# A change to a kernel

A Trainium2 kernel in raw Bass. Each change is traced through the code before it is run; then its result is given, and at the end why.

## The inputs

From the reference program:

~~~python
kernel_name = 'mk_gnn_ffn_d4_gnn_r32_be2b57'
~~~

The reference program's inputs, by name, type and shape:

~~~text
x: float32 [625, 768]
src: int32 [20000]
dst: int32 [20000]
L0_gnn_W1s: float32 [768, 768]
L0_gnn_b1s: float32 [768]
L0_gnn_W1d: float32 [768, 768]
L0_gnn_b1d: float32 [768]
L0_gnn_attn1: float32 [8, 96]
L0_gnn_ln1_w: float32 [768]
L0_gnn_ln1_b: float32 [768]
L0_gnn_Wos: float32 [768, 768]
L0_gnn_bos: float32 [768]
L0_gnn_Wod: float32 [768, 768]
L0_gnn_bod: float32 [768]
L0_gnn_attno: float32 [1, 768]
L0_gnn_lno_w: float32 [768]
L0_gnn_lno_b: float32 [768]
L0_ffn_router_w: float32 [768, 8]
L0_ffn_router_b: float32 [8]
L0_ffn_w1: float32 [8, 768, 3072]
L0_ffn_b1: float32 [8, 3072]
L0_ffn_w2: float32 [8, 3072, 768]
L0_ffn_b2: float32 [8, 768]
L1_gnn_W1: float32 [1024, 768]
L1_gnn_att_src1: float32 [8, 128]
L1_gnn_att_dst1: float32 [8, 128]
L1_gnn_b1: float32 [1024]
L1_gnn_W2: float32 [768, 1024]
L1_gnn_att_src2: float32 [1, 768]
L1_gnn_att_dst2: float32 [1, 768]
L1_gnn_b2: float32 [768]
L1_ffn_w_in: float32 [128, 768]
L1_ffn_g_in: float32 [768]
L1_ffn_w_out: float32 [768, 64]
L1_ffn_g_out: float32 [64]
L2_gnn_W: float32 [768, 768]
L2_gnn_b: float32 [768]
L2_ffn_gate_w: float32 [768, 6]
L2_ffn_gate_b: float32 [6]
L2_ffn_w1: float32 [6, 768, 96]
L2_ffn_b1: float32 [6, 96]
L2_ffn_w2: float32 [6, 96, 768]
L2_ffn_b2: float32 [6, 768]
L3_gnn_W1: float32 [768, 768]
L3_gnn_a_src1: float32 [4, 192]
L3_gnn_a_dst1: float32 [4, 192]
L3_gnn_b1: float32 [768]
L3_gnn_W2: float32 [768, 768]
L3_gnn_a_src2: float32 [4, 192]
L3_gnn_a_dst2: float32 [4, 192]
L3_gnn_b2: float32 [768]
L3_ffn_router_w: float32 [8, 768]
L3_ffn_router_b: float32 [8]
L3_ffn_expert_w: float32 [8, 768, 768]
L3_ffn_expert_b: float32 [8, 768]
~~~

## The kernel

This version passes the check below. Parts that the changes do not touch are left out, as marked.

~~~python
from contextlib import ExitStack
import numpy as np
import concourse.bass as bass
from concourse import mybir
F32 = mybir.dt.float32
BF16 = mybir.dt.bfloat16
F16 = mybir.dt.float16
F32R = mybir.dt.float32r
I32 = mybir.dt.int32
U32 = mybir.dt.uint32
ACT = mybir.ActivationFunctionType
ALU = mybir.AluOpType
AX_X = mybir.AxisListType.X
P = 128
SPLIT = 112
N = 625
R = 125
T = N // R
D = 768
KD = D // P
E = 20000
ET = -(-E // P)
EU = 12
# ... lines 24 to 26 left out
ES = (E + NQ * (P - 1)) // P
EW = -(-ES // 4) * 4
HB = D // 2
# ... lines 30 to 32 left out
FC = 2
NG = FF // (P * FC)
G1 = KD * FC * P + FC
G2 = FC * D
TU = 256
# ... lines 38 to 41 left out
TURN = (6, 7, 0)
NP = (T - 1) * R + P
G3 = KD // 2 * D
HALF = 313
HALVES = ((0, HALF), (HALF, N))
# ... lines 47 to 52 stand in the diff
    for c in range(T):
        a, end = c * N, (c + 1) * N
        while a < end:
# ... lines 56 to 68 left out
LINEARS = [
    (6, 768, 0), (6, 768, 0), (6, 768, 1), (6, 768, 1),
    (6, 1024, 3), (8, 768, 4), (6, 768, 6),
    (6, 768, 8), (6, 768, 9),
]
TR_CHUNKS = [6, 6, 6, 6, 8, 6, 6, 6, 6, 6, 6]
# ... lines 75 to 83 stand in the diff
        return T * (i - 1) + 2 * t + 2
    return T * i + t + 1
def unit_place(n):
# ... lines 87 to 91 left out
def build(nc, ins, out):
    ctx = ExitStack()
    with ctx:
        def sb(name, shape, dt=F32):
            return ctx.enter_context(nc.sbuf_tensor(name, shape, dt))
        def sem(name):
            return ctx.enter_context(nc.semaphore(name))
        def wait(eng, s, value):
            if isinstance(value, int) and value <= 0:
                return
            eng.wait_ge(s, value)
# ... lines 103 to 107 left out
        with ExitStack() as early:
            w1s = early.enter_context(nc.sbuf_tensor("w1s", [P, 2, 2, G2], F32R))
# ... lines 110 to 118 left out
            early.enter_context(nc.sbuf_tensor("between", [P, 2 * 6144 - 2 * T * GW - 3584 - 6 * P], F32))
            large_rows = early.enter_context(nc.sbuf_tensor("large_rows", [P, 2, T, GW], F32R))
            small_rows = early.enter_context(nc.sbuf_tensor("small_rows", [P, 2, T, 1024], F32R))
        WB = sb("WB", [P, 2 * 6144])
        O = sb("O", [P, T, 1024])
        F = sb("F", [P, T, 1024])
        PB = sb("PB", [P, 3840])
        X = sb("X", [R, T, D])
        XN = sb("XN", [P, T, D])
        XT = sb("XT", [P, 8, N])
        C = sb("C", [P, T, N])
        NEG = sb("NEG", [P, T, N])
        W = sb("W", [P, 4, N])
        PT = sb("PT", [P, 2, T, R])
# ... lines 133 to 137 left out
        ident = sb("ident", [P, P])
        AT = sb("AT", [8, T, R])
        iota8 = sb("iota8", [P, 8])
        stats = sb("stats", [R, T, 2, 6])
        mv = sb("mv", [R, T, 2])
        var = sb("var", [R, T])
        rstd = sb("rstd", [R, T])
# ... lines 145 to 152 left out
        degv = sb("degv", [R, T])
# ... lines 154 to 166 left out
        ones = sb("ones", [P, P])
        bs = sb("bs", [P, 16, T])
        ws = sb("ws", [P, 8])
        iotaU = sb("iotaU", [P, NU + 1])
        before = sb("before", [R, R])
# ... lines 172 to 185 left out
        XTz = XT[:, :, :].rearrange("p k n -> p (k n)")
        iota = XTz[:, 6 * N:7 * N]
        iota16 = XTz[:, 7 * N:7 * N + P // 2].bitcast(F16)
        earlier = XTz[:, 4688:4688 + P]
# ... lines 190 to 216 left out
        ltile = WB[0:R, 0:10000].rearrange("p (u n h) -> p u n h", u=2, h=8)
        ltile1 = WB[0:R, 0:T * N].rearrange("p (t n) -> p t n", t=T)
        blank = NEG[:, :, :].rearrange("p t n -> p (t n)")[:, 0:D * 2]
        wlin = [WB[:, at:at + 6144 if n in (4, 5) else at + 4608]
                for n, at in enumerate((7680, 0, 7680, 0, 0, 6144, 6144, 7680, 0))]
# ... lines 222 to 228 stand in the diff
        uw1 = [XN[:, :, :].rearrange("p t d -> p (t d)")[:, G1 * u:G1 * (u + 1)] for u in range(2)]
        uw2 = [PB[:, G2 * u:G2 * (u + 1)] for u in range(2)]
        ysmall = XTz[0:P // 2, 0:D].rearrange("p (h d) -> p h d", h=2)
        picked = [PB[:, 0:T * D].rearrange("p (t d) -> p t d", t=T), O[:, :, 0:D]]
        def mask(of=None):
            return (of or NEG)[0:R, :, :].rearrange("p t n -> p (t n)")
        def par(slot, width, w=None):
            return PB[0:R, slot * width:slot * width + (w or width)]
        PS = ctx.enter_context(nc.psum_tensor("PS", [P, 8, 512], F32))
        PSz = PS[:, :, :].rearrange("p b n -> p (b n)")
# ... lines 239 to 271 left out
        s_var = sem("variances_ready")
        s_rstd = sem("rstds_ready")
        s_mom = sem("row_variances_ready")
        s_root = sem("row_rstds_ready")
        s_rows = sem("rows_ready")
        s_trp = sem("transposed_in_psum")
        s_trc = sem("transposed_copied")
# ... lines 279 to 357 left out
        s_xl = sem("features_split")
        s_bw = sem("bit_weights_loaded")
        s_bclr = sem("bit_sums_cleared")
# ... lines 361 to 371 stand in the diff
        s_badd = sem("bit_output_added")
        s_sec = sem("section_done")
        s_store = sem("output_stored")
        block = ctx.enter_context(nc.Block())
        PARAMS = [
# ... lines 377 to 393 left out
        def _(sp):
            def in_two(out, rows, sem):
                for a, b in ((0, SPLIT), (SPLIT, R)):
                    sp.dma_start(out(a, b), rows(a, b)).then_inc(sem, 16)
            def params(g):
                wait(sp, s_pfree, g)
                width, names = PARAMS[g]
                for k, name in enumerate(names):
                    n = ins[name].shape[1]
                    sp.dma_start(PB[:, k * width:k * width + n], ins[name].to_broadcast([P, n]))\
                      .then_inc(s_par, 16)
# ... lines 405 to 531 left out
            sp.dma_start(WB[:, 0:768], ins["L1_ffn_w_in"]).then_inc(s_bw, 16)
            sp.dma_start(WB[0:64, 768:1536], ins["L1_ffn_w_out"]).then_inc(s_bw, 16)
# ... lines 534 to 540 left out
            sp.dma_start(WB[:, 0:3456], ins["L2_ffn_w1"]).then_inc(s_m2w, 16)
            sp.dma_start(WB[0:96, 3456:3462], ins["L2_ffn_b1"]).then_inc(s_m2w, 16)
# ... lines 543 to 557 left out
            sp.wait_ge(s_sec, 8)
            rows = out.rearrange("(t p) d -> p t d", p=R)
            in_two(lambda a, b: rows[a:b], lambda a, b: X[a:b], s_store)
# ... lines 561 to 576 stand in the diff
            def place_onehots():
                pool.wait_ge(s_place, 1)
# ... lines 579 to 627 left out
            for k in range(2):
                for t in range(T):
                    pool.indirect_dma_start(
                        out=slot_rows, out_offset=bass.IndirectOffsetOnAxis(ap=slots[:, k, t:t + 1], axis=0),
                        in_=XN[0:R, t, :], in_offset=None).then_inc(s_scr, 16)
# ... lines 633 to 647 left out
            for t in range(T):
                for k in range(2):
# ... lines 650 to 656 stand in the diff
            def bucket_offsets():
                pe.wait_ge(s_rowt, 1)
                pe.wait_ge(s_trc, 2 * T)
                pe.matmul(PS[:, 0, 0:NQ], earlier, in_bucket, start=True, stop=True)
                pe.matmul(PS[:, 0, 32:32 + NQ], ones[:], in_bucket, start=True, stop=True).then_inc(s_roff, 1)
            def move_edges(a, b):
                pe.wait_ge(s_trc, 2 * T)
# ... lines 664 to 668 left out
            def turn_targets():
                pe.wait_ge(s_sorted, 1)
                for k in range(2):
                    pe.transpose(PS[:, 1, k * P:(k + 1) * P], idf[:, 1 - k, 0:P], ident[:])
                    tr = pe.transpose(PS[0:ES - P, 1, (2 + k) * P:(3 + k) * P], idf[:, 1 - k, P:ES], ident[:])
                tr.then_inc(s_idt, 1)
# ... lines 675 to 680 left out
            def node_rows(out, i, cd, cs, a, b, first=True):
                for side, c in ((0, cs), (1, cd)):
                    for part in (large, little):
                        mm = pe.matmul(out, ohT[i % 3][:, (1 - side) * P:(2 - side) * P],
# ... lines 685 to 717 left out
            def second_edges():
# ... lines 719 to 721 left out
                for i in range(ES):
# ... lines 723 to 727 left out
                        pe.wait_ge(s_hd, ES + i - 3)
                    node_rows(zw[i % 4][:, 0, 0:HB], i, cd, cs, 0, HB)
# ... lines 730 to 753 stand in the diff
                        wait(pe, s_line, g - 3)
                        for k in range(kc):
                            mm = pe.matmul(PS[0:R, 4 + g % 4, 0:hw], XT[:, k, t * R:(t + 1) * R],
                                           w[:, k, half * hw:(half + 1) * hw], start=(k == 0), stop=(k == kc - 1))
                        mm.then_inc(s_linp, 1)
                    if between:
                        between(t)
            def attend(n):
# ... lines 762 to 769 left out
                def broadcast(head):
                    wait(pe, s_v, gat + T * head)
                    for a, b in ((0, 512), (512, N)):
                        mm = pe.matmul(PSz[0:R, a:b], ident[0:h, head:head + 1].to_broadcast([h, R]),
                                       AT[0:h].rearrange("h t n -> h (t n)")[:, a:b], start=True, stop=True)
                    mm.then_inc(s_bc, 1)
                def turn(s):
                    t = place(s)[1]
                    if kind == "average":
                        src = C[0:R, t, :]
                    else:
                        pe.wait_ge(s_e, soft + s + 1)
                        src = W[0:R, s % 4, :]
                    wait(pe, s_pt, every + s - 1)
                    for b in range(T):
                        tr = pe.transpose(PSz[0:R, 1024 * (1 + s % 2) + b * P:1024 * (1 + s % 2) + b * P + R],
                                          src[:, b * R:(b + 1) * R], ident[0:R, 0:R])
                    tr.then_inc(s_tp, 1)
                def sum_up(s):
# ... lines 789 to 792 left out
                    for half in range(2 if wide else 1):
                        cw = c // 2 if wide else c
                        col = head * c + half * cw
                        bank = 6 + (half if wide else s % 2)
                        for b in range(T):
                            mm = pe.matmul(PS[0:R, bank, 0:cw], PT[0:R, s % 2, b, :],
# ... lines 799 to 858 left out
                def turn(u, b):
                    if b == 0:
                        pe.wait_ge(s_ux, u * 16 + 16)
                    if b == 2:
                        wait(pe, s_ha, u * (NG * FC) - 1)
                    for k in range(2):
                        for s in range(SU):
                            tr = pe.transpose(PS[:, TURN[b], k * TU + s * P:k * TU + (s + 1) * P],
                                              urows[:, s, (2 * b + k) * P:(2 * b + k + 1) * P], ident[:])
                    tr.then_inc(s_ut, 1)
# ... lines 869 to 941 left out
            def mixture1():
                w1 = WB[:, 0:3456].rearrange("p (e k f) -> p e k f", e=6, k=KD)
# ... lines 944 to 946 left out
                for e in range(6):
                    for hf, (a, b) in enumerate(HALVES):
                        q = 2 * e + hf
                        wait(pe, s_mg, q - 3)
                        for k in range(KD):
                            mm = pe.matmul(PS[0:96, q % 4, 0:b - a], w1[:, e, k, :], XT[:, k, a:b],
                                           start=(k == 0), stop=(k == KD - 1))
                        mm.then_inc(s_ma, 1)
# ... lines 955 to 958 left out
            def mixture2():
                def two_experts(j):
                    for u in range(2):
                        pe.wait_ge(s_l3, j * 4 + 2 * u + 2)
                        for t in range(T):
                            d = u * T + t
                            wait(pe, s_md, MB3 + d + j * (2 * T) - 1)
                            for half in range(2):
                                for k in range(KD):
                                    for n, (a, b) in enumerate(((0, 0), (0, 1), (1, 0))):
                                        col = k % 3 * D + half * 384
                                        mm = pe.matmul(PS[:, 4 + 2 * ((MB3 + d) % 2) + half, 0:384],
                                                       XT2[:, a, k, t * R:t * R + P],
                                                       w3s[:, 2 * u + k // 3, b, col:col + 384],
                                                       start=(k == 0 and n == 0), stop=(k == KD - 1 and n == 2))
                            mm.then_inc(s_mb, 1)
                pe.wait_ge(s_xl, 1)
# ... lines 976 to 1003 stand in the diff
            linear(0, lambda t: bucket_offsets() if t == 1 else move_edges(NB * (t - 2), NB * (t - 1)) if t else None)
            linear(1, lambda t: move_edges(NB * (T + t - 2), NB * (T + t - 1)))
# ... lines 1006 to 1008 left out
            attend(0)
            transpose_rows(1, XN)
# ... lines 1011 to 1013 left out
            attend(1)
            pe.wait_ge(s_const, 48)
            transpose_rows(2, XN)
            route(0, 2)
            ranks()
            pe.wait_ge(s_slots, 1)
# ... lines 1020 to 1045 stand in the diff
            mix_bias(2)
            pe.wait_ge(s_mixd, 3 * T)
            mixture2()
        @block.scalar
        def _(act):
            def transpose_rows(n):
                per = TR_CHUNKS[n] // 2
                for t in range(T):
                    for half in range(2):
                        g = 2 * T * n + 2 * t + half
                        act.wait_ge(s_trp, g + 1)
                        act.copy(XT[:, half * per:(half + 1) * per, t * R:(t + 1) * R],
                                 PS[:, g % 4, 0:per * R].rearrange("p (k n) -> p k n", k=per)).then_inc(s_trc, 1)
            def round_table(g, side, tiles):
                for k, t in tiles:
# ... lines 1061 to 1063 left out
                    act.copy(large[side][:, t, :], (F, O)[side][0:R, t, 0:GW]).then_inc(s_hi, 1)
# ... lines 1065 to 1067 left out
            def turned_targets():
                act.wait_ge(s_idt, 1)
                act.copy(idT[:, 0, :], PS[:, 1, 0:2 * P])
                act.copy(idT[0:ES - P, 1, :], PS[0:ES - P, 1, 2 * P:4 * P]).then_inc(s_idc, 1)
            def edge_parts(g):
# ... lines 1073 to 1081 left out
                def turned_onehot(i):
                    act.wait_ge(s_tg, ES * g + i + 1)
                    wait(act, s_zp, ES * g + i - 2)
                    act.activation(ohT[i % 3], tgap[i % 2][0:R], ACT.Relu, bias=ones[0:R, 0:1],
                                   scale=-1.0).then_inc(s_tt, 1)
# ... lines 1087 to 1113 left out
            def attend(n):
                h, kind = HEADS[n]["h"], HEADS[n]["kind"]
                soft = units_before(n, ("table", "gat"))
                every = units_before(n, ("table", "gat", "average"))
                gats = sum(s["kind"] == "gat" for s in HEADS[:n])
                heads = sum(s["h"] for s in HEADS[:n] if s["kind"] == "gat")
                units = T * h
                place = unit_place(n)
                if kind == "gat":
                    act.wait_ge(s_astp, gats + 1)
                    act.copy(AT[0:h], PSz[0:h, 0:T * P].rearrange("h (t n) -> h t n", t=T)[:, :, 0:R])\
                       .then_inc(s_ast, 1)
                for s in range(units + 2):
                    if kind == "gat" and s < units:
                        head, t = place(s)
                        act.wait_ge(s_bc, heads + head + 1)
                        wait(act, s_tp, every + s - 3)
                        act.activation(W[0:R, s % 4, :], PSz[0:R, 0:N], ACT.Identity, scale=-1.0,
                                       bias=a_d[:, t, head:head + 1]).then_inc(s_v, 1)
                    if kind != "average" and 1 <= s <= units:
                        v = s - 1
                        act.wait_ge(s_lm, soft + v + 1)
                        act.activation(W[0:R, v % 4, :], W[0:R, v % 4, :], ACT.Exp,
                                       bias=mn[:, v % 4:v % 4 + 1], scale=-1.0,
                                       accum_out=den[:, v % 4:v % 4 + 1]).then_inc(s_e, 1)
                    if s >= 2:
                        v = s - 2
                        act.wait_ge(s_tp, every + v + 1)
                        wait(act, s_op, every + v - 1)
                        act.copy(PT[0:R, v % 2],
                                 PSz[0:R, 1024 * (1 + v % 2):1024 * (1 + v % 2) + T * P]
                                 .rearrange("p (b n) -> p b n", b=T)[:, :, 0:R]).then_inc(s_pt, 1)
                    if n == 1 and s >= h + 3 and (s - 3) % h == 0:
                        elu_exp(n, (s - 3) // h - 1)
                for t in {0: range(T), 1: [T - 2, T - 1]}.get(n, []):
                    elu_exp(n, t)
# ... lines 1150 to 1225 left out
            def mixture1():
                hT = Oz[0:96, 0:2 * N].rearrange("p (u n) -> p u n", u=2)
                act.wait_ge(s_m2w, 48)
                for e in range(6):
                    wait(act, s_mb, T * (e - 1))
                    for hf, (a, b) in enumerate(HALVES):
                        q = 2 * e + hf
                        act.wait_ge(s_ma, q + 1)
                        act.activation(hT[:, e % 2, a:b], PS[0:96, q % 4, 0:b - a], ACT.Gelu,
                                       bias=WB[0:96, 3456 + e:3457 + e]).then_inc(s_mg, 1)
            def mixture2():
                def round_expert(e, u):
                    wait(act, s_mb, MB3 + (e - 1) * T)
                    for half in range(2):
                        act.wait_ge(s_m3w[half], e * 16 + 16)
                        act.copy(w3s[:, 2 * u + half, 0, :], uw3[half]).then_inc(s_h3, 1)
                act.wait_ge(s_sec, 7)
                act.wait_ge(s_trc, 2 * T * 11)
                act.copy(XT2[:, 0, :, 0:N], XT[:, 0:KD, :]).then_inc(s_xh, 1)
                for e in range(2):
                    for half in range(2):
                        act.wait_ge(s_m3w[half], e * 16 + 16)
                        act.copy(w3s[:, 2 * e + half, 0, :], uw3[half]).then_inc(s_h3, 1)
                for u in range(2):
                    round_expert(2 + u, u)
# ... lines 1251 to 1270 stand in the diff
            round_tables(0)
            turned_targets()
            for g in range(2):
# ... lines 1274 to 1279 left out
                attend(g)
            transpose_rows(2)
            route(0)
            mix_bias(0)
            mixture0()
# ... lines 1285 to 1290 stand in the diff
            log_counts(1)
            attend(4)
            transpose_rows(7)
# ... lines 1294 to 1305 left out
        def _(dve):
            linked = [0]
            def link(ins):
                linked[0] += 1
                ins.then_inc(s_link, 1)
                dve.wait_ge(s_link, linked[0])
            def params(g):
                if g == 4:
                    dve.wait_ge(s_bw, 16 * (2 + len(PARAMS[4][1])))
                else:
                    dve.wait_ge(s_par, 16 * par_total[g + 1])
# ... lines 1317 to 1328 stand in the diff
                    moments(t, src)
                for t in range(T):
                    if not measured and t + ahead < T:
                        moments(t + ahead, src)
                    dve.wait_ge(s_root, root_count(n, t))
                    if w is None:
                        ins = dve.tensor_scalar(rows(t, dst), rows(t, src), mv[:, t, 0:1], rstd[:, t:t + 1],
                                                ALU.subtract, ALU.mult)
                    else:
                        link(dve.scalar_tensor_tensor(out=rows(t, dst), in0=rows(t, src), scalar=mv[:, t, 0:1],
                                                      in1=w, op0=ALU.subtract, op1=ALU.mult))
                        ins = dve.scalar_tensor_tensor(out=rows(t, dst), in0=rows(t, dst), scalar=rstd[:, t:t + 1],
                                                       in1=b, op0=ALU.mult, op1=ALU.add)
                    if tr is not None:
                        ins.then_inc(s_rows, 1)
                if tr is None:
                    link(ins)
# ... lines 1346 to 1543 left out
            def attend(n, onto_x=False, settled=None):
# ... lines 1545 to 1550 left out
                def front(s):
# ... lines 1552 to 1554 left out
                    if kind == "gat":
                        dve.wait_ge(s_v, gat + s + 1)
                        link(dve.scalar_tensor_tensor(out=w, in0=w, scalar=0.2, in1=w, op0=ALU.mult, op1=ALU.min))
                        src = w
                    else:
                        wait(dve, s_tp, every + s - 3)
                        if n == 0:
                            dve.wait_ge(s_lt[t % 2], 32 * (t // 2 + 1))
                            src = ltile[:, t % 2, :, head]
                        else:
                            dve.wait_ge(s_lt[1], 32 * 3)
                            src = ltile1[:, t, :]
                    dve.tensor_tensor_reduce(out=w, in0=src, in1=NEG[0:R, t, :], scale=1.0, scalar=-NEGBIG / 10,
                                             op0=ALU.add, op1=ALU.min, accum_out=mn[:, r:r + 1]).then_inc(s_lm, 1)
                def back(s):
# ... lines 1570 to 1572 left out
                    dve.reciprocal(rden[:, s % 8:s % 8 + 1], rden[:, s % 8:s % 8 + 1]).then_inc(s_p, 1)
                def evacuate(s):
                    head, t = place(s)
                    dve.wait_ge(s_op, every + s + 1)
                    if kind == "average":
                        scale = dinv[:, t:t + 1]
                    else:
                        dve.wait_ge(s_p, soft + s + 1)
                        scale = rden[:, s % 8:s % 8 + 1]
                    to = X if onto_x else O
# ... lines 1583 to 1586 left out
                    if onto_x:
                        dve.scalar_tensor_tensor(out=o, in0=i, scalar=scale, in1=o, op0=ALU.mult, op1=ALU.add)\
# ... lines 1589 to 1595 stand in the diff
                    if kind != "average" and s < units:
                        front(s)
                    if kind != "average" and 1 <= s <= units:
                        back(s - 1)
                    if s >= 3:
                        evacuate(s - 3)
                        if settled:
# ... lines 1603 to 1605 left out
            def negative_part(g, t):
                dve.tensor_scalar(par(t % 2, D), rows(t, O), 0.0, None, ALU.min).then_inc(s_neg, 1)
# ... lines 1608 to 1614 left out
            def graph_norm(g, t):
                dve.wait_ge(s_root, root_count(1 + g, t))
# ... lines 1617 to 1620 left out
                if g == 0:
                    ins.then_inc(s_rows, 1)
# ... lines 1623 to 1626 left out
            def normal_rows(n, t):
                dve.wait_ge(s_root, root_count(n, t))
                dve.tensor_scalar(rows(t, XN), X[:, t, :], mv[:, t, 0:1], rstd[:, t:t + 1],
                                  ALU.subtract, ALU.mult).then_inc(s_rows, 1)
# ... lines 1631 to 1884 left out
            def mixture2():
                def split_expert(e, u):
                    for half in range(2):
                        dve.wait_ge(s_h3, e * 2 + half + 1)
                        dve.tensor_tensor(w3s[:, 2 * u + half, 1, :], uw3[half], w3s[:, 2 * u + half, 0, :].bitcast(F32),
                                          ALU.subtract).then_inc(s_l3, 1)
# ... lines 1891 to 1897 left out
                for k in range(KD):
                    ins = dve.tensor_scalar(XT2[:, 0, k, N:NP], ident[:, 0:NP - N], 0.0, None, ALU.mult)
                    ins = dve.tensor_scalar(XT2[:, 1, k, N:NP], ident[:, 0:NP - N], 0.0, None, ALU.mult)
                dve.wait_ge(s_xh, 1)
                dve.tensor_tensor(XT2[:, 1, :, 0:N], XT[:, 0:KD, :], XT2[:, 0, :, 0:N].bitcast(F32), ALU.subtract)\
                   .then_inc(s_xl, 1)
                for e in range(2):
                    split_expert(e, e)
                two_experts(0)
# ... lines 1907 to 1984 stand in the diff
                announce(s_sec)
            dve.memset(mhalf[:], -0.5).then_inc(s_mh, 1)
            dve.memset(ones[:], 1.0)
            dve.wait_ge(s_x, 32)
            layer_norm(0, X, XN, tr=0)
# ... lines 1990 to 1998 left out
            for g in range(2):
# ... lines 2000 to 2012 left out
                if g == 0:
                    first_last()
                    dve.wait_ge(s_rows, 2 * T)
# ... lines 2016 to 2026 left out
            params(2)
            attention_terms(4, 1024, 8)
            attend(2)
            bias_relu(1024, 2)
            dve.wait_ge(s_rows, 5 * T)
# ... lines 2032 to 2052 stand in the diff
            bias_to_x(0)
            mask_start()
            attend(4, onto_x=True)
            announce(s_pfree)
            section_end()
            layer_norm(10, X, XN, tr=7, measured=True)
# ... lines 2059 to 2069 left out
            dve.wait_ge(s_rows, 10 * T)
# ... lines 2071 to 2116 left out
    w1 = a["L0_ffn_w1"].reshape(8, KD, P, NG, FC * P).transpose(0, 3, 2, 1, 4).reshape(8 * NG, P, -1)
# ... lines 2118 to 2142 left out
~~~

## The check

Each version is built for the chip and then run in the instruction-level simulator with its race detector on. The run must end, and the outputs must be finite and agree with the reference within bounds. A version can fail by a data race, a semaphore race, a deadlock, NaN or inf, wrong values, a read of memory that it has not written, or a refusal by the build. The simulator fills memory that was never written with NaN and refuses most reads of bytes that still belong to an earlier tile. The race detector takes semaphore waits and drains, with what follows from them, as order. Queue order serves between TensorE's matmuls and transposes, except in the row-tile case below; on another engine it does not order a compute instruction's write after an earlier compute instruction's read, whatever the distance. It also counts as data races, when nothing orders them, two engines on one PSUM bank and 32-partition quadrant, reads included; two matmuls from different row tiles of one tiling mode into one bank and quadrant; and two Pool instructions in which different Q7 cores both read or both write the same 16 partitions, the cores being counted from each operand's start partition. A wait on an engine's compute instruction covers its earlier compute instructions. Most reads of SBUF or PSUM bytes last written under another tensor's name are refused, padding included.

## Change 1, to the kernel above

~~~diff
--- before.py
+++ after.py
@@ -47,6 +47,7 @@
 NEGBIG = -1.0e30
 TINY = 1.0e-16
 LN_EPS = 1.0e-5
+RMS_EPS = 1.0e-6
 ROUND = 12582912.0
 def count_segments():
     out = []
@@ -75,9 +76,10 @@
 LINEARS_DONE = [2, 4, 5, 6, 7, 8, 9]
 MB3 = 6 * T
 ROOTS = 13
-NOT_NORMS = (6, 7, 9)
+WHOLE = (9, 7)
+NORMS = [n for n in range(ROOTS) if n not in (6,) + WHOLE]
 def root_count(n, t):
-    i = [k for k in range(ROOTS) if k not in NOT_NORMS].index(n)
+    i = NORMS.index(n)
     if n == 2:
         return T * i + 2 * t + 1
     if n == 3:
@@ -222,7 +224,12 @@
         TMP = W[:, :, :].rearrange("p a b -> p (a b)")[0:R, 0:1024]
         TMP2 = W[:, :, :].rearrange("p a b -> p (a b)")[0:R, 1024:2048]
         uw3 = [C[:, :, :].rearrange("p t n -> p (t n)")[:, 0:G3], NEG[:, :, :].rearrange("p t n -> p (t n)")[:, 0:G3]]
-        hidT = WB[0:64, 3072:3072 + N].rearrange("p (t n) -> p t n", t=T)
+        bit_q = [WB[0:R, 1536 + HB * t:1536 + HB * (t + 1)].bitcast(BF16) for t in range(T)]
+        hidT = WB[0:64, 3456:3456 + (N + 1) // 2].bitcast(BF16)[:, 0:N].rearrange("p (t n) -> p t n", t=T)
+        bit_w1 = WB[:, 3776:3776 + HB].bitcast(BF16)
+        bit_w2 = WB[0:64, 4160:4160 + HB].bitcast(BF16)
+        ident16 = WB[:, 4544:4544 + P // 2].bitcast(BF16)
+        XT16 = XTz[:, 0:KD * N // 2].bitcast(BF16).rearrange("p (k n) -> p k n", k=KD)
         uout = Fz[:, 256:256 + SU * D].rearrange("p (s d) -> p s d", s=SU)
         urows = Fz[:, 256 + SU * D:256 + 2 * SU * D].rearrange("p (s d) -> p s d", s=SU)
         hid = Fz[:, 256 + 2 * SU * D:256 + 2 * SU * D + 2 * FC * TU].rearrange("p (u n) -> p u n", u=2)
@@ -361,11 +368,8 @@
         s_babs = sem("bit_weight_sums_ready")
         s_bpe = sem("bit_products_ready")
         s_bwq = sem("bit_weights_rounded")
-        s_by = sem("bit_rows_normalised")
-        s_bya = sem("bit_rows_absolute")
         s_bh = sem("bit_hidden_ready")
         s_bsil = sem("bit_silu_ready")
-        s_by2 = sem("bit_hidden_normalised")
         s_bq2 = sem("bit_hidden_rounded")
         s_bqt = sem("bit_hidden_transposed")
         s_bout = sem("bit_output_in_psum")
@@ -561,16 +565,15 @@
             sp.wait_ge(s_store, 32)
         @block.gpsimd
         def _(pool):
-            norms = [n for n in range(ROOTS) if n not in NOT_NORMS]
             def root(n, t):
                 pool.wait_ge(s_mom, root_count(n, t))
                 pool.tensor_tensor(rstd[:, t:t + 1], var[:, t:t + 1], mhalf[:, t:t + 1], ALU.pow).then_inc(s_root, 1)
             def rsqrt(n):
-                if n in norms:
+                if n in NORMS:
                     for t in range(T):
                         root(n, t)
                 else:
-                    pool.wait_ge(s_var, NOT_NORMS.index(n) + 1)
+                    pool.wait_ge(s_var, WHOLE.index(n) + 1)
                     pool.tensor_tensor(degr[:] if n == 9 else rstd[:], degv[:] if n == 9 else var[:], mhalf[:], ALU.pow)\
                         .then_inc(s_rstd, 1)
             LAG = 6
@@ -650,7 +653,7 @@
                     pool.indirect_dma_start(
                         out=picked[k][0:R, t, :], out_offset=None, in_=slot_outs,
                         in_offset=bass.IndirectOffsetOnAxis(ap=slots[:, k, t:t + 1], axis=0)).then_inc(s_gat[t], 16)
-            for n in range(4, ROOTS):
+            for n in (4, 9, 5, 7, 8, 10, 11, 12):
                 rsqrt(n)
         @block.tensor
         def _(pe):
@@ -730,24 +733,30 @@
                     if i % 4 == 1 and i // 4 + 1 < EW // 4:
                         then = blocks_of(i // 4 + 1)
                     node_rows(zw[i % 4][:, 1, 0:GW - HB], i, cd, cs, HB, GW).then_inc(s_zp, 1)
+            def transpose_tile(n, src, t):
+                per = TR_CHUNKS[n] // 2
+                pe.wait_ge(s_rows, T * n + t + 1)
+                for half in range(2):
+                    g = 2 * T * n + 2 * t + half
+                    wait(pe, s_trc, g - 3)
+                    for k in range(per):
+                        kk = half * per + k
+                        tr = pe.transpose(PS[:, g % 4, k * R:(k + 1) * R],
+                                          src[0:R, t, kk * P:(kk + 1) * P], ident[0:R, 0:R])
+                    tr.then_inc(s_trp, 1)
             def transpose_rows(n, src):
-                per = TR_CHUNKS[n] // 2
-                for t in range(T):
-                    pe.wait_ge(s_rows, T * n + t + 1)
-                    for half in range(2):
-                        g = 2 * T * n + 2 * t + half
-                        wait(pe, s_trc, g - 3)
-                        for k in range(per):
-                            kk = half * per + k
-                            tr = pe.transpose(PS[:, g % 4, k * R:(k + 1) * R],
-                                              src[0:R, t, kk * P:(kk + 1) * P], ident[0:R, 0:R])
-                        tr.then_inc(s_trp, 1)
-            def linear(n, between=None):
+                for t in range(T):
+                    transpose_tile(n, src, t)
+            def linear(n, between=None, src=None):
                 kc, width, m = LINEARS[n]
+                if src is not None:
+                    transpose_tile(m, src, 0)
                 w = wlin[n][:, 0:kc * width].rearrange("p (k c) -> p k c", k=kc)
                 hw = width // 2
                 pe.wait_ge(s_wl[n % 2], 16 * (n // 2 + 1))
                 for t in range(T):
+                    if src is not None and t + 1 < T:
+                        transpose_tile(m, src, t + 1)
                     pe.wait_ge(s_trc, 2 * T * m + 2 * t + 2)
                     for half in range(2):
                         g = 2 * T * n + 2 * t + half
@@ -976,28 +985,43 @@
                 two_experts(0)
                 with pe.Fori(1, 4) as j:
                     two_experts(j)
+            def bit_weight_sums():
+                pe.wait_ge(s_trc, 2 * T * 5)
+                pe.wait_ge(s_babs, 1)
+                pe.matmul(PS[:, 3, 200:202], ones[:], ws[:, 0:2], start=True, stop=True).then_inc(s_bpe, 1)
             def bit_layer():
-                w1 = WB[:, 0:768].rearrange("p (k o) -> p k o", k=KD)
-                pe.wait_ge(s_babs, 1)
-                pe.matmul(PS[:, 4, 0:2], ones[:], ws[:, 0:2], start=True, stop=True).then_inc(s_bpe, 1)
-                transpose_rows(5, O)
+                w1 = bit_w1.rearrange("p (k o) -> p k o", k=KD)
+                def turn(t):
+                    pe.wait_ge(s_rows, T * 5 + t + 1)
+                    for half in range(2):
+                        g = 2 * T * 5 + 2 * t + half
+                        wait(pe, s_trc, g - 3)
+                        for k in range(KD // 2):
+                            kk = half * (KD // 2) + k
+                            mm = pe.matmul(PS[:, g % 4, k * R:(k + 1) * R], bit_q[t][:, kk * P:(kk + 1) * P],
+                                           ident16[0:R, 0:R], start=True, stop=True)
+                        mm.then_inc(s_trp, 1)
+                turn(0)
                 pe.wait_ge(s_bwq, 1)
                 for t in range(T):
+                    if t + 1 < T:
+                        turn(t + 1)
                     pe.wait_ge(s_trc, 2 * T * 5 + 2 * t + 2)
                     for k in range(KD):
-                        mm = pe.matmul(PS[0:R, 5 + t // 3, (t % 3) * P:(t % 3 + 1) * P],
-                                       XT[:, k, t * R:(t + 1) * R], w1[:, k, :], start=(k == 0), stop=(k == KD - 1))
+                        mm = pe.matmul(PSz[0:R, 5 * 512 + t * P:5 * 512 + (t + 1) * P],
+                                       XT16[:, k, t * R:(t + 1) * R], w1[:, k, :], start=(k == 0), stop=(k == KD - 1))
                 mm.then_inc(s_bpe, 1)
                 pe.wait_ge(s_bq2, 1)
                 for t in range(T):
-                    tr = pe.transpose(PSz[0:64, t * P:t * P + R], O[0:R, t, 0:64], ident[0:R, 0:R])
-                tr.then_inc(s_bpe, 1)
+                    mm = pe.matmul(PSz[0:64, t * P:t * P + R], O[0:R, t, 320:352].bitcast(BF16), ident16[0:R, 0:R],
+                                   start=True, stop=True)
+                mm.then_inc(s_bpe, 1)
                 pe.wait_ge(s_bqt, 1)
                 for t in range(T):
                     wait(pe, s_badd, t - 1)
                     for half in range(2):
-                        mm = pe.matmul(PS[0:R, 4 * (t % 2) + 2 + half, 0:384], hidT[:, t, :],
-                                       WB[0:64, 768 + half * 384:768 + (half + 1) * 384], start=True, stop=True)
+                        mm = pe.matmul(PS[0:R, 4 + 2 * (t % 2) + half, 0:384], hidT[:, t, :],
+                                       bit_w2[:, half * 384:(half + 1) * 384], start=True, stop=True)
                     mm.then_inc(s_bout, 1)
             pe.wait_ge(s_idx, 48)
             transpose_rows(0, XN)
@@ -1020,26 +1044,21 @@
             mix_bias(0)
             pe.wait_ge(s_mixd, T)
             mixture0()
-            transpose_rows(3, XN)
-            linear(4)
+            linear(4, src=XN)
             attend(2)
-            transpose_rows(4, O)
-            linear(5)
+            linear(5, lambda t: bit_weight_sums() if t == T - 1 else None, src=O)
             attend(3)
             bit_layer()
-            transpose_rows(6, XN)
-            linear(6)
+            linear(6, src=XN)
             attend(4)
             transpose_rows(7, XN)
             route(1, 7)
             mix_bias(1)
             pe.wait_ge(s_mixd, 2 * T)
             mixture1()
-            transpose_rows(8, XN)
-            linear(7)
+            linear(7, src=XN)
             attend(5)
-            transpose_rows(9, O)
-            linear(8)
+            linear(8, src=O)
             attend(6)
             transpose_rows(10, XN)
             route(2, 10)
@@ -1251,20 +1270,22 @@
                 with act.Fori(2, 4) as j:
                     for u in range(2):
                         round_expert(j * 2 + u, u)
+            def bit_weight_sums():
+                act.wait_ge(s_bw, 16 * (2 + len(PARAMS[4][1])))
+                act.copy(ident16, ident[:])
+                act.wait_ge(s_bclr, 1)
+                act.activation(WB[:, 4608:5376], WB[:, 0:768], ACT.Abs, accum_out=ws[:, 0:1])
+                act.activation(WB[0:64, 5376:6144], WB[0:64, 768:1536], ACT.Abs, accum_out=ws[0:64, 1:2])\
+                   .then_inc(s_babs, 1)
             def bit_layer():
-                act.wait_ge(s_bw, 16 * (2 + len(PARAMS[4][1])))
-                act.wait_ge(s_bclr, 1)
-                act.activation(WB[:, 1536:2304], WB[:, 0:768], ACT.Abs, accum_out=ws[:, 0:1])
-                act.activation(WB[0:64, 2304:3072], WB[0:64, 768:1536], ACT.Abs, accum_out=ws[0:64, 1:2])\
-                   .then_inc(s_babs, 1)
-                for t in range(T):
-                    act.wait_ge(s_by, t + 1)
-                    act.activation(F[0:R, t, 0:D], O[0:R, t, 0:D], ACT.Abs).then_inc(s_bya, 1)
-                transpose_rows(5)
+                for t in range(T):
+                    for half in range(2):
+                        g = 2 * T * 5 + 2 * t + half
+                        act.wait_ge(s_trp, g + 1)
+                        act.copy(XT16[:, half * KD // 2:(half + 1) * KD // 2, t * R:(t + 1) * R],
+                                 PS[:, g % 4, 0:KD // 2 * R].rearrange("p (k n) -> p k n", k=KD // 2)).then_inc(s_trc, 1)
                 act.wait_ge(s_bh, 1)
                 act.activation(F[0:R, 0:T, 0:64], O[0:R, 0:T, 192:256], ACT.Silu).then_inc(s_bsil, 1)
-                act.wait_ge(s_by2, 1)
-                act.activation(F[0:R, 0:T, 512:576], O[0:R, 0:T, 64:128], ACT.Abs).then_inc(s_bya, 1)
                 act.wait_ge(s_bpe, 3)
                 act.copy(hidT, PSz[0:64, 0:T * P].rearrange("h (t n) -> h t n", t=T)[:, :, 0:R]).then_inc(s_bqt, 1)
             transpose_rows(0)
@@ -1285,6 +1306,7 @@
             transpose_rows(3)
             attend(2)
             transpose_rows(4)
+            bit_weight_sums()
             attend(3)
             bit_layer()
             transpose_rows(6)
@@ -1317,12 +1339,16 @@
                 return PARAMS[g][0]
             def rows(t, buf, width=D):
                 return buf[0:R, t, 0:width]
-            def moments(t, src):
+            def moments(t, src, rms=False):
                 for half in range(2):
                     ins = dve.bn_stats(stats[:, t, half, :], src[0:R, t, half * 384:(half + 1) * 384])
                 link(ins)
                 link(dve.bn_aggr(mv[:, t, :], stats[:, t].rearrange("p h s -> p (h s)")))
-                dve.tensor_scalar(var[:, t:t + 1], mv[:, t, 1:2], LN_EPS, None, ALU.add).then_inc(s_mom, 1)
+                if rms:
+                    dve.tensor_scalar(var[:, t:t + 1], mv[:, t, 1:2], 1.0 + RMS_EPS, RMS_EPS * LN_EPS, ALU.mult, ALU.add)\
+                       .then_inc(s_mom, 1)
+                else:
+                    dve.tensor_scalar(var[:, t:t + 1], mv[:, t, 1:2], LN_EPS, None, ALU.add).then_inc(s_mom, 1)
             def layer_norm(n, src, dst, tr=None, w=None, b=None, width=D, measured=False):
                 ahead = 2
                 for t in range(0 if measured else ahead):
@@ -1589,7 +1615,7 @@
                            .then_inc(s_out, 1)
                         if head == h - 1:
                             dve.wait_ge(s_out, every + s + 1)
-                            moments(t, X)
+                            moments(t, X, rms=n == 3)
                     else:
                         dve.tensor_scalar(o, i, scale, None, ALU.mult).then_inc(s_out, 1)
                 for s in range(units + 3):
@@ -1907,78 +1933,79 @@
                 with dve.Fori(1, 3) as j:
                     two_experts(j)
                 two_experts(3, more=False)
-            def bit_layer():
-                dve.memset(ws[:], 0.0).then_inc(s_bclr, 1)
-                params(4)
-                for t in range(T):
-                    ins = dve.tensor_tensor_reduce(out=rows(t, O), in0=rows(t, XN), in1=rows(t, XN), scale=1.0,
-                                                   scalar=0.0, op0=ALU.mult, op1=ALU.add, accum_out=bs[0:R, 0, t:t + 1])
+            def with_self_loops():
+                for t in range(T):
+                    ins = dve.tensor_tensor(C[0:R, t, t * R:(t + 1) * R], C[0:R, t, t * R:(t + 1) * R],
+                                            ident[0:R, 0:R], ALU.add)
                 link(ins)
-                dve.tensor_scalar(var[:], bs[0:R, 0, :], 1.0 / D, 1.0e-6, ALU.mult, ALU.add).then_inc(s_var, 1)
-                dve.wait_ge(s_rstd, 1)
-                for t in range(T):
-                    dve.scalar_tensor_tensor(out=rows(t, O), in0=rows(t, XN), scalar=rstd[:, t:t + 1], in1=par(3, D),
-                                             op0=ALU.mult, op1=ALU.mult).then_inc(s_by, 1)
+                dve.tensor_reduce(degv[:], C[0:R], AX_X, ALU.add).then_inc(s_var, 1)
+            def bit_weights():
                 dve.wait_ge(s_bpe, 1)
-                dve.tensor_scalar(ws[:, 2:3], PS[:, 4, 0:1], 1.0 / (P * D), 1.0e-5, ALU.mult, ALU.max)
-                link(dve.tensor_scalar(ws[:, 3:4], PS[:, 4, 1:2], 1.0 / (64 * D), 1.0e-5, ALU.mult, ALU.max))
+                dve.tensor_scalar(ws[:, 2:3], PS[:, 3, 200:201], 1.0 / (P * D), 1.0e-5, ALU.mult, ALU.max)
+                link(dve.tensor_scalar(ws[:, 3:4], PS[:, 3, 201:202], 1.0 / (64 * D), 1.0e-5, ALU.mult, ALU.max))
                 link(dve.reciprocal(ws[:, 4:6], ws[:, 2:4]))
-                for w, k in ((WB[:, 0:768], 4), (WB[0:64, 768:1536], 5)):
+                for w, q, k in ((WB[:, 0:768], bit_w1, 4), (WB[0:64, 768:1536], bit_w2, 5)):
                     np_ = w.shape[0]
                     link(dve.tensor_scalar(w, w, ws[0:np_, k:k + 1], -1.0, ALU.mult, ALU.max))
                     link(dve.tensor_scalar(w, w, ROUND, ROUND + 1.0, ALU.add, ALU.min))
-                    ins = dve.tensor_scalar(w, w, ROUND, None, ALU.subtract)
+                    ins = dve.tensor_scalar(q, w, ROUND, None, ALU.subtract)
                 ins.then_inc(s_bwq, 1)
-                def quantise(width, src_abs, at, k):
-                    for t in range(T):
-                        dve.wait_ge(s_bya, (t + 1) if k == 0 else (T + 1))
-                        ins = dve.tensor_reduce(bs[0:R, 1 + k, t:t + 1], src_abs(t), AX_X, ALU.max)
+            def bit_rows(t):
+                if t == 0:
+                    params(4)
+                y = rows(t, O)
+                top_of, inverse, scale = [bs[0:R, k, t:t + 1] for k in (1, 3, 5)]
+                link(dve.scalar_tensor_tensor(out=y, in0=X[:, t, :], scalar=mv[:, t, 0:1], in1=par(3, D),
+                                              op0=ALU.subtract, op1=ALU.mult))
+                link(dve.tensor_reduce(top_of, y, AX_X, ALU.max, apply_absolute_value=True))
+                dve.wait_ge(s_root, root_count(5, t))
+                link(dve.tensor_scalar(top_of, top_of, rstd[:, t:t + 1], 1.0e-5, ALU.mult, ALU.max))
+                link(dve.reciprocal(inverse, top_of))
+                link(dve.tensor_scalar(inverse, inverse, rstd[:, t:t + 1], 127.0, ALU.mult, ALU.mult))
+                link(dve.tensor_scalar(y, y, inverse, -128.0, ALU.mult, ALU.max))
+                link(dve.tensor_scalar(y, y, ROUND, ROUND + 127.0, ALU.add, ALU.min))
+                dve.tensor_scalar(bit_q[t], y, ROUND, None, ALU.subtract).then_inc(s_rows, 1)
+                ins = dve.tensor_scalar(scale, top_of, 1.0 / 127.0, ws[0:R, 2:3], ALU.mult, ALU.mult)
+                if t == T - 1:
                     link(ins)
-                    link(dve.tensor_scalar(bs[0:R, 1 + k, :], bs[0:R, 1 + k, :], 1.0e-5, None, ALU.max))
-                    link(dve.reciprocal(bs[0:R, 3 + k, :], bs[0:R, 1 + k, :]))
-                    link(dve.tensor_scalar(bs[0:R, 3 + k, :], bs[0:R, 3 + k, :], 127.0, None, ALU.mult))
-                    link(dve.tensor_scalar(bs[0:R, 5 + k, :], bs[0:R, 1 + k, :], 1.0 / 127.0, ws[0:R, 2 + k:3 + k],
-                                           ALU.mult, ALU.mult))
-                    for t in range(T):
-                        y, q = at(t)
-                        link(dve.tensor_scalar(q, y, bs[0:R, 3 + k, t:t + 1], -128.0, ALU.mult, ALU.max))
-                        link(dve.tensor_scalar(q, q, ROUND, ROUND + 127.0, ALU.add, ALU.min))
-                        ins = dve.tensor_scalar(q, q, ROUND, None, ALU.subtract)
-                        if k == 0:
-                            ins.then_inc(s_rows, 1)
-                    if k == 1:
-                        ins.then_inc(s_bq2, 1)
-                quantise(D, lambda t: rows(t, F), lambda t: (rows(t, O), rows(t, O)), 0)
+            def bit_layer():
+                def of_tiles(ap, width):
+                    return ap.rearrange("p (t o) -> p t o", o=1).to_broadcast([R, T, width])
+                h, g, y, sq = [O[0:R, 0:T, a:b] for a, b in ((128, 256), (0, 64), (256, 320), (64, 128))]
+                q = O[0:R, 0:T, 320:352].bitcast(BF16)
                 dve.wait_ge(s_bpe, 2)
-                for t in range(T):
-                    ins = dve.tensor_scalar(O[0:R, t, 128:256], PS[0:R, 5 + t // 3, (t % 3) * P:(t % 3 + 1) * P],
-                                            bs[0:R, 5, t:t + 1], None, ALU.mult)
-                ins.then_inc(s_bh, 1)
+                dve.tensor_tensor(h, PSz[0:R, 5 * 512:5 * 512 + T * P].rearrange("p (t n) -> p t n", t=T),
+                                  of_tiles(bs[0:R, 5, :], P), ALU.mult).then_inc(s_bh, 1)
                 dve.wait_ge(s_bh, 1)
                 dve.wait_ge(s_bsil, 1)
-                link(dve.tensor_tensor(O[0:R, 0:T, 0:64], F[0:R, 0:T, 0:64], O[0:R, 0:T, 128:192], ALU.mult))
-                for t in range(T):
-                    ins = dve.tensor_tensor_reduce(out=O[0:R, t, 64:128], in0=O[0:R, t, 0:64], in1=O[0:R, t, 0:64],
-                                                   scale=1.0, scalar=0.0, op0=ALU.mult, op1=ALU.add,
-                                                   accum_out=bs[0:R, 7, t:t + 1])
-                link(ins)
-                dve.tensor_scalar(var[:], bs[0:R, 7, :], 1.0 / 64, 1.0e-6, ALU.mult, ALU.add).then_inc(s_var, 1)
+                link(dve.tensor_tensor(g, F[0:R, 0:T, 0:64], h[:, :, 0:64], ALU.mult))
+                link(dve.tensor_tensor(sq, g, g, ALU.mult))
+                link(dve.tensor_reduce(bs[0:R, 7, :], sq, AX_X, ALU.add))
+                dve.tensor_scalar(var[:], bs[0:R, 7, :], 1.0 / 64, RMS_EPS, ALU.mult, ALU.add).then_inc(s_var, 1)
+                link(dve.tensor_tensor(y, g, PB[0:R, 4 * D:4 * D + 64].rearrange("p (o n) -> p o n", o=1)
+                                       .to_broadcast([R, T, 64]), ALU.mult))
+                link(dve.tensor_reduce(bs[0:R, 2, :], y, AX_X, ALU.max, apply_absolute_value=True))
                 dve.wait_ge(s_rstd, 2)
-                for t in range(T):
-                    ins = dve.scalar_tensor_tensor(out=O[0:R, t, 64:128], in0=O[0:R, t, 0:64],
-                                                   scalar=rstd[:, t:t + 1], in1=PB[0:R, 4 * D:4 * D + 64],
-                                                   op0=ALU.mult, op1=ALU.mult)
-                ins.then_inc(s_by2, 1)
-                dve.wait_ge(s_by2, 1)
-                quantise(64, lambda t: F[0:R, t, 512:576], lambda t: (O[0:R, t, 64:128], O[0:R, t, 0:64]), 1)
+                link(dve.tensor_tensor(bs[0:R, 2, :], bs[0:R, 2, :], rstd[:], ALU.mult))
+                link(dve.tensor_scalar(bs[0:R, 2, :], bs[0:R, 2, :], 1.0e-5, None, ALU.max))
+                link(dve.reciprocal(bs[0:R, 4, :], bs[0:R, 2, :]))
+                link(dve.scalar_tensor_tensor(out=bs[0:R, 4, :], in0=bs[0:R, 4, :], scalar=127.0, in1=rstd[:],
+                                              op0=ALU.mult, op1=ALU.mult))
+                link(dve.tensor_tensor(y, y, of_tiles(bs[0:R, 4, :], 64), ALU.mult))
+                link(dve.tensor_scalar(y, y, ROUND, ROUND + 127.0, ALU.add, ALU.min))
+                dve.tensor_scalar(q, y, ROUND, -128.0, ALU.subtract, ALU.max).then_inc(s_bq2, 1)
+                link(dve.tensor_scalar(bs[0:R, 6, :], bs[0:R, 2, :], 1.0 / 127.0, ws[0:R, 3:4], ALU.mult, ALU.mult))
                 for t in range(T):
                     dve.wait_ge(s_bout, t + 1)
-                    bank = 4 * (t % 2) + 2
+                    bank = 4 + 2 * (t % 2)
                     dve.scalar_tensor_tensor(out=in_halves(X[:, t, :]), in0=PS[0:R, bank:bank + 2, 0:384],
                                              scalar=bs[0:R, 6, t:t + 1], in1=in_halves(X[:, t, :]),
                                              op0=ALU.mult, op1=ALU.add).then_inc(s_badd, 1)
                     dve.wait_ge(s_badd, t + 1)
                     moments(t, X)
+                    if t:
+                        normal_rows(8, t - 1)
+                normal_rows(8, T - 1)
             def announce(s):
                 dve.nop().then_inc(s, 1)
             def section_end():
@@ -2032,21 +2059,17 @@
             announce(s_pfree)
             params(3)
             bias_to_x(2)
+            dve.memset(ws[:], 0.0).then_inc(s_bclr, 1)
+            with_self_loops()
             attention_terms(5, 768, 1)
-            attend(3, onto_x=True)
+            bit_weights()
+            attend(3, onto_x=True, settled=bit_rows)
             announce(s_pfree)
             section_end()
-            layer_norm(5, X, XN, measured=True)
             bit_layer()
             announce(s_pfree)
             section_end()
-            layer_norm(8, X, XN, tr=6, measured=True)
-            for t in range(T):
-                ins = dve.tensor_tensor(C[0:R, t, t * R:(t + 1) * R], C[0:R, t, t * R:(t + 1) * R],
-                                        ident[0:R, 0:R], ALU.add)
-            link(ins)
-            dve.tensor_reduce(degv[:], C[0:R], AX_X, ALU.add).then_inc(s_var, 1)
-            dve.wait_ge(s_rstd, 3)
+            dve.wait_ge(s_rstd, 1)
             link(dve.tensor_copy(dinv[:], degr[:]))
             params(5)
             scaled_rows(6)
~~~

### Trace

1. The hunks, in the order of the diff.
 - Constants: `RMS_EPS`, `WHOLE = (9, 7)`, `NORMS`, and `root_count` on `NORMS`.
 - WB views: `bit_q`, `hidT`, `bit_w1`, `bit_w2`, `ident16`. `XT16` lies over XT.
 - Semaphores `s_by`, `s_bya`, `s_by2` go.
 - Pool: root order 4, 9, 5, 7, 8, 10, 11, 12.
 - PE: `transpose_tile`, `linear(..., src=)` which interleaves transposes, `bit_weight_sums` in bank 3, and a new `bit_layer` whose output goes to banks 4 to 7.
 - ACT: `bit_weight_sums` before `attend(3)`, and bf16 copies.
 - DVE: `moments(rms=)`, `with_self_loops`, `bit_weights`, `bit_rows` inside `attend(3)`, and `normal_rows(8, ...)` inside `bit_layer`.

2. Root counts. `NORMS` is 0 to 5, 8, 10, 11, 12, the same list as before. `s_var` now gets 1 from `with_self_loops` (n=9, waited as 1) and 2 from `bit_layer` (n=7, waited as 2). DVE waits `s_rstd` 2 in `bit_layer` and 1 afterwards. Pool takes 9 before 5, which is DVE's order. The counts agree.

3. WB extents. `bit_q` covers 1536 to 3456. `hidT` covers 3456 to 3769. `bit_w1` starts at 3776 and ends at 4160, `bit_w2` ends at 4544, and `ident16` ends at 4608. The Abs scratch is 4608 to 6144. `wlin[5]` begins at 6144. Nothing overlaps. PE reads `ident16` after waiting `s_babs`, whose ACT instruction follows the copy. `XT16` needs 1875 words, which is 6·625 bf16.

4. Arithmetic. Layer norm followed by RMS gives 1/sqrt(v + e6·(v + eps)), which is v·(1+e6) + e6·eps, as `moments` writes it. Quantised integers from −128 to 127 are exact in bf16. The positive rstd commutes with the absolute maximum. No wrong value appears.

5. Could ACT's early wait on `s_bw` block `attend(3)`? DVE announces the fourth `s_pfree` only after `attend(3)`. The parameter loads counted on `s_bw` stand in lines left out. They target slots 3 and 4 of PB, which three 768-wide slots would leave free. The printed lines show no cycle. `s_bclr` comes from DVE after `bias_to_x(2)` and before `attention_terms(5, 768, 1)`, so it needs none of linear 5's matmuls. No cycle arises there either.

6. Bank 3 columns 200:202. PE waits `s_trc` 50, so every transpose up to g=49 is copied out. DVE reads these columns before `front(0)`, and PE's `turn(0)` of `attend(3)` writes bank 3 only after `s_e`, which follows `s_lm`. That read is ordered.

7. Bit products. Columns 2560 to 3200 of PSz are banks 5 and 6. The t=4 group starts after `turn(4)`, hence after `bit_rows(4)`, which follows DVE's evacuations. Each group finishes before the next start flag, and the Trainium skill's PSUM page says that flag clears bits and not data. DVE's h read has one PSUM operand. The hidden transposes use banks 0 and 1 after `s_trc` 60. Both are ordered.

8. Output loop of `bit_layer`. `PS[0:R, 4 + 2 * (t % 2) + half, 0:384]`:
 - t=0 uses banks 4 and 5, t=1 banks 6 and 7, t=2 banks 4 and 5, t=3 banks 6 and 7, t=4 banks 4 and 5.
 - `wait(pe, s_badd, t - 1)` makes t=4 wait for 3, so within the loop the reuse is safe.
 - DVE reads banks 4 and 5 for t=4 in its last trip.

9. What may PE do after issuing t=4? Next comes `linear(6, src=XN)`.
 - `transpose_tile(6, XN, 0)` waits `s_rows` 31 and writes banks 0 and 1 (g=60, 61).
 - At t=0, `transpose_tile(6, XN, 1)` waits `s_rows` 32 and writes banks 2 and 3.
 - Then `pe.wait_ge(s_trc, 2 * T * m + 2 * t + 2)` asks for 62, the ACT copies of tile 0.
 - Then `wait(pe, s_line, g - 3)` with g=60 asks for 57, while linears 0 to 5 account for 60.
 - The matmul then writes `PS[0:R, 4 + g % 4, 0:hw]`, bank 4, and with g=61 bank 5.

10. When does DVE bring `s_rows` to 32? In `bit_layer` trip t=1 does add(1), moments(1), `normal_rows(8, 0)` giving 31. Trip t=2 does add(2), moments(2), `normal_rows(8, 1)` giving 32. Only then come add(3) on banks 6 and 7 and add(4) on banks 4 and 5. So 32 proves that add(2) is done and says nothing of add(4).

11. Does another wait close this? `s_trc` 62 follows from PE's transposes of tile 0 alone. `s_line` counts earlier linears. `s_wl[0]` at 64 is the load of `wlin[6]`, at WB 6144 to 10752, an area free since linear 5. Its issuing lines are left out, but nothing printed ties it to add(4). The old code ran `transpose_rows(6, XN)` whole, which needed `s_rows` 35 and thus every add. That order went with the interleaving. Banks 4 and 5 at partitions 0 to 124 are therefore written by PE with DVE's read of tile 4 unordered, and the same bytes overlap.

12. Tile 1 of linear 6 uses g=62, 63 in banks 6 and 7, after `s_rows` 33, which DVE gives after add(3). That one is ordered, so the fault is limited to tile 0. For `linear(5, src=O)` the rows come after DVE's evacuation of `attend(2)`. Those banks are closed.

13. Weighing. The unordered pair is PE's first matmuls of linear 6 into banks 4 and 5 against DVE's `scalar_tensor_tensor` for t=4. The detector flags it whatever the timing, and the same PSUM page names a PE write beside a VectorE read in one bank and quadrant as a collision. Only an unseen late weight load could hide it. The possible block on `s_bw` ranks below. The forecast is a data race.

Verdict before the run: it fails with a data race (chance of passing: 12 in 100).

### Result

The version failed with a data race.

~~~text
PsumBankConflict: PSUM bank conflict (core 0): DVE READ(PS) and the earlier PE WRITE(PS) both use PSUM bank 4, partitions 0-31, and nothing orders them: the earlier instruction is PE instruction #9180 and engine DVE is only synchronized with PE instructions through #9166.
Prior Instruction I-55661 :  PE Matmult out=[dt.float32@PS_set+2048:[[4096, 125], [1, 384]]] in=[dt.float32@WB_set+6912:[[12288, 128], [1, 384]], dt.float32@XT_set+625:[[5000, 128], [1, 125]]] start_tensor_calc=False stop_tensor_calc=False tile_size=(128, 128) tile_position=(0, 0) 
Current Instruction I-73236 : DVE TensorScalarPtr wait:S[bit_output_in_psum]>=5 out=[dt.float32@X_set+3072:[[3840, 125], [1, 768]]] in=[dt.float32@PS_set+2048:[[4096, 125], [512, 2], [1, 384]], dt.float32@bs_set+34:[[80, 125], [1, 1]], dt.float32@X_set+3072:[[3840, 125], [1, 768]]] op0=AluOpType.mult reverse0=False op1=AluOpType.add reverse1=False apply_transpose=False is_tensor_scalar_addr=False is_scalar_tensor_tensor=True is_tensor_tensor_scan=False negate_second_output=False  update:S[bit_output_added]++1
~~~

## Trying a fix

Steps 9 to 11 already found this. The PE Matmult is linear 6, tile 0, k=1 (WB 6912, XT 625) on bank 4; the DVE read waits `bit_output_in_psum` 5, so it is add(4). The repair owes PE `s_badd` at T. Linear 7 would have the same gap if its rows came before mixture1's last add; those lines are left out, and `s_md` at MB3 would close it.

~~~diff
--- before.py
+++ after.py
@@ -759,4 +759,8 @@
                         transpose_tile(m, src, t + 1)
                     pe.wait_ge(s_trc, 2 * T * m + 2 * t + 2)
+                    if n == 6 and t == 0:
+                        pe.wait_ge(s_badd, T)
+                    if n == 7 and t == 0:
+                        pe.wait_ge(s_md, MB3)
                     for half in range(2):
                         g = 2 * T * n + 2 * t + half
~~~

`s_badd` reaches 5 only after add(4), which needs `s_bout` 5, issued before linear 6, so the wait orders bank 4 and cannot block. Transposes of tiles 0 and 1 still run ahead. The `s_md` wait rests on mixture1 counting MB3 adds, as mixture2's own waits suggest. The main risk is a later fault in left-out lines, such as rows of linear 8 published before attend(5)'s last evacuation. Chance of passing: 80 in 100.

The patched version passed the check.

The pass confirms that PE waiting for `s_badd` 5 orders the last addition before tile 0 of linear 6; the patched version was not run on a chip. It cures the fault. The transposes of tiles 0 and 1 may still run ahead; the first products lose their overlap with additions 3 and 4. The `s_md` wait guesses at left-out lines of mixture1, and no run tested it alone.

## Why change 1 failed

The deciding rule stands in the check: two engines on one PSUM bank and 32-partition quadrant need an order, reads included. Before the change `transpose_rows(6, XN)` demanded `s_rows` 35, and DVE gave that only after every addition. The change removed this order by two edits together: `linear(6, src=XN)` lets tile 0's products start at `s_rows` 32, and DVE now calls `normal_rows(8, t - 1)` between the additions, where `layer_norm(8, X, XN, tr=6, measured=True)` gave every row after `bit_layer()`.

A chip could be harmed (not run): the PSUM page of the Trainium skill describes status 1004 and wrong reads for such a collision, and the matmul may also overwrite tile 4's output before it is added.

The trace in hindsight. The forecast was right, and by the real cause. Steps 9 and 10 decided it, with step 11's check of the other waits, and these hold. Step 11's sentence "That order went with the interleaving" gives only half of the reason: with `layer_norm(8, ...)` left after `bit_layer()`, even `s_rows` 31 would have followed every addition.

Recounted: 31, 32 and 35 for `s_rows`, 62 for `s_trc`, 57 against 60 for `s_line`, 64 for `s_wl[0]`, and 6144 to 10752 for `wlin[6]` all hold.

Step 11's doubt about a late weight load, in left-out lines, is settled: it did not order the pair. Step 5's possible block on `s_bw` also rested on left-out lines. The patched version passes with those waits unchanged, so that doubt is settled for the simulator.

To carry over. When a whole pass of transposes is interleaved with the matmuls that follow it, recount what each per-tile wait proves, from the place where the producer now signals it. The removed wait for the last tile may have been all that ordered the previous phase's last PSUM read before the bank's reuse.
